# Conditioned token mixing, quantised gated feed-forward, convolution, and fp8 output projection

A Trainium2 kernel in raw Bass, and a series of changes to it. Each change is traced through the code, then its result is given.

The kernel takes 2048 tokens in four tiles of 512: the tensor engine mixes each tile and multiplies it with dequantised gate, up and down weights plus low-rank terms over 11 chunks, while the scalar, vector and pool engines evict, activate and add. SP stores each of the sixteen groups to `turned` as it finishes and, from the last tile on, loads them back rearranged into `xt`, a ring of eight. The tensor engine's `convolve(g)` writes group g into bank `g % 4` of `ps`; the scalar engine's `conv_evict` copies that bank to `t_t` and the vector engine's `conv_sum` takes its absolute maximum. The maximum sets a scale, the values are rounded to fp8 in `q_fp8`, and the result of a last matmul is added to the input from `x_nat` and stored. Each engine runs its own instruction stream, and explicit semaphore waits order all crossings.

## The inputs

The reference program's inputs, by name, type and shape:

~~~text
x: float32 [64, 32, 512]
cond_128: float32 [64, 128]
fside_S_0: float32 [32]
L0_cond_W0: float32 [128, 128]
L0_cond_b0: float32 [128]
L0_cond_W1: float32 [128, 128]
L0_cond_b1: float32 [128]
L0_cond_W2: float32 [128, 8]
L0_cond_b2: float32 [8]
L0_cond_weight: float32 [8, 32, 32, 1]
L0_cond_bias_k: float32 [8, 32]
L0_ffn_gate_q: int32 [1376, 512]
L0_ffn_gate_scale: float32 [1376]
L0_ffn_gate_A: float32 [512, 32]
L0_ffn_gate_B: float32 [32, 1376]
L0_ffn_up_q: int32 [1376, 512]
L0_ffn_up_scale: float32 [1376]
L0_ffn_up_A: float32 [512, 32]
L0_ffn_up_B: float32 [32, 1376]
L0_ffn_down_q: int32 [512, 1376]
L0_ffn_down_scale: float32 [512]
L0_ffn_down_A: float32 [1376, 32]
L0_ffn_down_B: float32 [32, 512]
L1_cond_weight: float32 [32, 8, 9]
L1_cond_c_weight: float32 [32, 128]
L1_ffn_weight: float32 [512, 512]
~~~

## The kernel

This version passes the check below. Parts that the changes do not touch are left out, as marked.

~~~python
from contextlib import ExitStack
from concourse import mybir
F32 = mybir.dt.float32
F32R = mybir.dt.float32r
BF16 = mybir.dt.bfloat16
I32 = mybir.dt.int32
ACT = mybir.ActivationFunctionType
ALU = mybir.AluOpType
AX_X = mybir.AxisListType.X
P = 128
B, S, H = 64, 32, 512
TOKENS = B * S
I = 1376
R = 32
EXPERTS = 8
TAPS, PAD = 9, 4
CONV_GROUPS = 4
Q_ZERO, Q_STEP, LR_SCALE = 7.5, 0.005, 0.02
FP8_MAX, AMAX_MIN = 448.0, 1e-12
HC = H // P
IC = -(-I // P)
GROUPS = TOKENS // P
GB = P // S
TILE = 512
TILES = TOKENS // TILE
TG = TILE // P
PHASES = H // P
SHIFTS = 3
CG = S // CONV_GROUPS
STEPS = (1,) + (2,) * (GROUPS // 2 - 1) + (1,)
RING = 8
OUTS = 4
WARM = (4, 2, 1, 6, 1, 2)
LRC = R * I // P
MIX_BANK, BIAS_BANK = 5, 4
FIRST_BANK = (6, 3, 7, MIX_BANK)
EARLY = 6
XT = 8
CONV_BANKS = 4
CONV_AFTER = (3, 3, 2, 8)
LATE = GROUPS - TG
LOADS = ((8, 11), (11, 13), (13, 14), (14, 15))
CONV_FROM = tuple(sum(CONV_AFTER[:j]) for j in range(TG))
XMAX, WMAX = GROUPS, GROUPS + 2
W_SPREAD = 5
W_EACH = 3
W_STEPS = 4
ROUND_SCALE, ROUND_MIN = 2.0 ** 20, 1.5 * 2.0 ** 14
COND_WIDTHS = (B, P, P, EXPERTS, 1, 1, EXPERTS)
COND_AT = tuple(sum(COND_WIDTHS[:n]) for n in range(len(COND_WIDTHS)))
COND_COLS = sum(COND_WIDTHS)
OB = P // S
def width(ic):
    return min(P, I - ic * P)
def build(nc, x, cond_pack, cond_w, bias_k, gate_q, up_q, gate_s, up_s,
          lr_a, lr_b, down_q, down_s, down_a, down_b, conv_w, ctx_w, fside, ffn_w,
          batch_mask, ident_in, sel_in, turned, bias_row, lr_b_rows, out):
    with ExitStack() as ctx:
        def sb(name, shape, dt, stack=ctx):
            return stack.enter_context(nc.sbuf_tensor(name, shape, dt))
        def sem(name):
            return ctx.enter_context(nc.semaphore(name))
        ps = ctx.enter_context(nc.psum_tensor("ps", [P, 8, 512], F32))
        x_nat = sb("x_nat", [P, GROUPS, H], F32)
        conv_wt = sb("conv_wt", [P, SHIFTS, P], F32)
        ctx_rhs = sb("ctx_rhs", [P, GB, S], F32R)
        ctx_pick = sb("ctx_pick", [P, GROUPS], F32R)
        mix_kept = sb("mix_kept", [P, H], F32)
        diag = sb("diag", [P, P], F32)
# ... lines 70 to 82 left out
        agg_b = sb("agg_b", [P, TOKENS], F32)
        mix = sb("mix", [P, GROUPS, P], F32)
        a_buf = sb("a_buf", [P, 2, TILE], F32)
        b_buf = sb("b_buf", [P, 2, TILE], F32)
# ... lines 87 to 111 left out
        stage_sel = sb("stage_sel", [P, P], F32, early)
        stage_mask = sb("stage_mask", [P, GB + GROUPS], F32, early)
        stage_side = sb("stage_side", [P, S], F32, early)
        stage_ctx_w = sb("stage_ctx_w", [P, S], F32, early)
        used = 4 * (COND_COLS + 2 * B + 3 * EXPERTS + B + 6 + S + S // OB * P + TILE + HC * 2 * R + P
                    + GB + GROUPS + S + S)
        pad_h = sb("pad_h", [P, (4 * IC * TILE - used) // 4 + 32], F32, early)
        stage_lr_b = sb("stage_lr_b", [P, 2, LRC], F32, early)
# ... lines 120 to 139 left out
        def plain(ap):
            return ap.bitcast(F32)
# ... lines 142 to 153 left out
        sel_w_in = sem("sel_w_in")
        x_in = [sem(f"x_in{t}") for t in range(TILES)]
        lr_in = sem("lr_in")
        lrb_in = sem("lrb_in")
# ... lines 158 to 200 left out
        x2_ready, x2_last = sem("x2_ready"), sem("x2_last")
        stored, stored_late = sem("stored"), [sem(f"stored_late{j}") for j in range(TG)]
        xt_in = [sem(f"xt_in{n}") for n in range(XT)]
        xt_zero = sem("xt_zero")
        conv_mm, z_ready = sem("conv_mm"), sem("z_ready")
        amax_ready = sem("amax_ready")
        wmax, w_diag, w_row_mm, w_steps = sem("wmax"), sem("w_diag"), sem("w_row_mm"), sem("w_steps")
        xmax, x_diag, x_row_mm, x_steps = sem("xmax"), sem("x_diag"), sem("x_row_mm"), sem("x_steps")
# ... lines 209 to 218 left out
        def slot_width(n):
            kind, ic = slots[n]
            return H if kind == "down" else HC * width(ic)
        def slot(n):
            return x_nat[:, GROUPS - RING + n % RING, 0:slot_width(n)].bitcast(I32)
        def slot_dram(n):
            kind, ic = slots[n]
            a = {"gate": gate_q, "up": up_q, "down": down_q}[kind]
            return a[:, H * ic:H * ic + slot_width(n)]
        def slot_weights(n):
            kind, ic = slots[n]
            w = {"gate": gate_w[:], "up": up_w[:], "down": down_w[:].rearrange("p c n -> p (c n)")}[kind]
            return w[:, H * ic:H * ic + slot_width(n)]
        def bank(ic, n):
            return 4 * (ic % 2) + n
# ... lines 234 to 238 left out
        def by_chunk(ap, k):
            return ap[:, 0:k * H].rearrange("p (c q) -> p c q", c=HC)
        def fused(g):
            return g % 4 != 3
        def evicted_before(g, by_act):
            return sum(fused(e) == by_act for e in range(g))
        def wait_evicted(engine, g):
            if fused(g):
                engine.wait_ge(o_act, evicted_before(g + 1, True))
            else:
                engine.wait_ge(o_dve, evicted_before(g + 1, False))
        def wait_o_free(engine, n, g):
            if n >= OUTS and g == steps[n][0]:
                engine.wait_ge(out_done[n % OUTS], 16 * (n // OUTS))
        def o_rows(n, g):
            j = g - steps[n][0]
            return o_buf[:, n % OUTS, j * H:(j + 1) * H]
        def x_tile(dram, t):
            return dram[t * TILE:(t + 1) * TILE, :].rearrange("(g p) h -> p g h", p=P)
        def mix_cells(src, q, b, g0, g1):
            cells = src[q * S:(q + 1) * S, :].rearrange("p (o g b) -> p b g o", g=GROUPS, b=GB)[:, b, g0:g1]
            blocks = mix[b * S:(b + 1) * S, g0:g1, b * S:(b + 1) * S].rearrange("p g (o q) -> p q g o", q=OB)[:, q]
            return blocks, cells
# ... lines 262 to 264 left out
        def _(sp):
# ... lines 266 to 270 left out
            def load_slot(n):
                if n >= RING:
                    sp.wait_ge(q_ready, n - RING + 1)
                sp.dma_start(slot(n), slot_dram(n)).then_inc(q_in[n % RING], 16)
            sp.dma_start(stage_lr_b[:].rearrange("p m n -> p (m n)"), lr_b).then_inc(lrb_in, 16)
            load_slot(0)
            sp.dma_start(x_nat[:, 0:TG, :], x_tile(x, 0)).then_inc(x_in[0], 16)
            for n in range(1, 4):
                load_slot(n)
# ... lines 280 to 301 left out
            for n in range(RING, 2 * IC):
                load_slot(n)
            sp.dma_start(x_nat[:, TG:2 * TG, :], x_tile(x, 1)).then_inc(x_in[1], 16)
            for n in range(2 * IC, 3 * IC):
                load_slot(n)
            sp.wait_ge(q_ready, 3 * IC)
            for t in range(2, TILES):
                sp.dma_start(x_nat[:, t * TG:(t + 1) * TG, :], x_tile(x, t)).then_inc(x_in[t], 16)
            def store(g):
                if g == GROUPS - 1:
                    sp.wait_ge(x2_last, 1)
                else:
                    sp.wait_ge(x2_ready, g + 1)
                sp.dma_start(turned[g], x_nat[:, g, :]).then_inc(stored if g < LATE else stored_late[g - LATE], 16)
            def load(g):
                if g < LATE:
                    sp.wait_ge(stored, 16 * LATE)
                else:
                    sp.wait_ge(stored_late[g - LATE], 16)
                if g < XT:
                    sp.wait_ge(q_mm, 2 * TILES * IC)
                    sp.wait_ge(xt_zero, XT)
                else:
                    sp.wait_ge(conv_mm, g - XT + 1)
                sp.dma_start(xt[g % XT][:, :, 1:P + 1],
                             turned[g].rearrange("(b c) (k n) -> (c k) b n", b=GB, n=P)
                             ).then_inc(xt_in[g % XT], 16)
            for g in range((TILES - 1) * TG):
                if g == (TILES - 1) * TG - 1:
                    sp.wait_ge(cond_mm, TILES * HC)
                    sp.dma_start(ffn_f, ffn_w).then_inc(ffn_in, 16)
                store(g)
            for g in range(XT):
                load(g)
            for j in range(TG):
                for g in range(*LOADS[j]):
                    load(g)
                store(LATE + j)
            for g in range(LOADS[-1][1], GROUPS):
                load(g)
            for n, (g, k) in enumerate(steps):
                for e in range(g, g + k):
                    wait_evicted(sp, e)
                sp.dma_start(out[g * P:(g + k) * P, :].rearrange("(k p) h -> p k h", p=P),
                             o_buf[:, n % OUTS, 0:k * H].rearrange("p (k h) -> p k h", k=k)
                             ).then_inc(out_done[n % OUTS], 16)
            for n in range(OUTS):
                sp.wait_ge(out_done[n], 16 * len(range(n, len(steps), OUTS)))
        @block.tensor
        def _(pe):
            mm = nc.tensor.matmul
            def keep_clock(n):
                for _ in range(n):
                    mm(ps[:, 7, :], warm_ones[:, 0:P], warm_ones[:], start=True, stop=True)
            pe.wait_ge(const_set, 2)
            keep_clock(WARM[0])
            pe.wait_ge(cond_in, 16)
            mm(ps[:, 0, 0:B], w0_sb, cond_sb, start=True, stop=True).then_inc(h0_mm, 1)
            keep_clock(WARM[1])
            pe.wait_ge(h0_act, 1)
            mm(ps[:, 1, 0:B], w1_sb, h0[:], start=True, stop=True).then_inc(h1_mm, 1)
            keep_clock(WARM[2])
            pe.wait_ge(h1_act, 1)
            mm(ps[0:B, 2, 0:EXPERTS], h1[:], w2_sb, start=True, stop=True).then_inc(logit_mm, 1)
            keep_clock(WARM[3])
            pe.wait_ge(soft, 4)
            pe.wait_ge(lr_in, 2 * 16)
            nc.tensor.transpose(ps[0:EXPERTS, 3, 0:B], att[:], ident[0:B, 0:B]).then_inc(att_tr, 1)
            pe.wait_ge(att_ready, 1)
# ... lines 371 to 379 left out
            def condition(t):
                pe.wait_ge(x_in[t], 16)
                for c in range(HC):
                    to = FIRST_BANK[c] if t == 0 else c
                    if to == MIX_BANK:
                        pe.wait_ge(mix_saved, 1)
                    for g in range(t * TG, (t + 1) * TG):
                        last = mm(ps[:, to, (g % TG) * P:(g % TG + 1) * P], x_nat[:, g, c * P:(c + 1) * P],
                                  mix[:, g, :], start=True, stop=True)
                    last.then_inc(cond_mm, 1)
            def down_repeat(t):
                pe.wait_ge(pd_hi_ready, t + 1)
                pe.wait_ge(pd_lo_ready, t + 1)
                mm(ps[:, 7, :], sel[:], pd[:], start=True, stop=True).then_inc(seld_mm, 1)
            def down_low_rank(t, j):
                if j == 0:
                    pe.wait_ge(t4d_hi_ready, t + 1)
                    pe.wait_ge(t4d_lo_ready, t + 1)
                mm(ps[:, 6 + j % 2, :], t4d[:, j * P:(j + 1) * P], down_b4[:],
                   start=True, stop=True).then_inc(down_l_mm, 1)
            def down(t, j):
# ... lines 401 to 404 left out
                if j >= 2:
                    pe.wait_ge(y_ready, t * TG + j - 1)
                for ic in range(IC):
                    k = width(ic)
                    if j == 0:
                        pe.wait_ge(h_lo_ready, t * IC + ic + 1)
                        if t == 0:
                            pe.wait_ge(q_ready, 2 * IC + ic + 1)
                    if j == 1 and ic == 3:
                        down_repeat(t)
                    if j == 1 and ic == 8:
                        down_low_rank(t, 0)
                    for part in (h_hi, h_lo):
                        first, end = ic == 0 and part is h_hi, ic == IC - 1 and part is h_lo
                        if j == 0:
                            low = mm(ps[0:2 * R, 6, :], down_a_w[0:k, ic].rearrange("p m r -> p (m r)"),
# ... lines 421 to 426 left out
                if j > 0:
                    down_low_rank(t, j)
            def quantised_chunk(t, ic, m, c):
                if t == 0 and c == 0:
                    pe.wait_ge(q_ready, 2 * ic + m + 1)
                w = (gate_w, up_w)[m]
                k = width(ic)
                for part in (x1_hi, x1_lo):
                    last = mm(ps[0:k, bank(ic, 2 * m), :], w[:, H * ic + c * k:H * ic + (c + 1) * k],
                              part[:, c, :], start=c == 0 and part is x1_hi, stop=c == HC - 1 and part is x1_lo)
                if c == HC - 1:
                    last.then_inc(q_mm, 1)
            def quantised(t, ic, m):
                for c in range(HC):
                    quantised_chunk(t, ic, m, c)
            def low_rank(t, ic, m):
                mm(ps[0:width(ic), bank(ic, 2 * m + 1), :], lr_b4[:, m, ic * P:ic * P + width(ic)], t4[m],
                   start=True, stop=True).then_inc(l_mm, 1)
            def spread(diagonal, to, mm_sem):
                pe.wait_ge(diagonal, 1)
                mm(ps[:, to, 0:P], ones[:], diag[:], start=True, stop=True).then_inc(mm_sem, 1)
            def convolve(g):
                pe.wait_ge(xt_in[g % XT], 16 * (g // XT + 1))
                if g == 0:
                    pe.wait_ge(conv_in, 4 * 16)
                    pe.wait_ge(ctx_ready, 2)
                    pe.wait_ge(u_ready, TILES * IC)
                if g >= CONV_BANKS:
                    pe.wait_ge(z_ready, g - CONV_BANKS + 1)
                    pe.wait_ge(amax_ready, g - CONV_BANKS + 1)
                to = ps[:, g % CONV_BANKS, :]
                for b in range(GB):
                    for k in range(SHIFTS):
                        mm(to[:, b * P:(b + 1) * P], xt[g % XT][:, b, k:k + P], conv_wt[:, k],
                           start=b == 0 and k == 0, stop=False)
                mm(to.rearrange("p (b f o) -> p b f o", b=GB, f=PHASES), ctx_pick[:, g:g + 1].to_broadcast([P, P]),
                   ctx_rhs[:].unsqueeze(2).to_broadcast([P, GB, PHASES, S]),
                   start=False, stop=True).then_inc(conv_mm, 1)
            keep_clock(WARM[5])
            pe.wait_ge(mix_ready, 2)
            condition(0)
            def context():
                pe.wait_ge(conv_in, 4 * 16)
                for m in range(2):
                    last = mm(ps[m * B:(m + 1) * B, 3, 0:S], cond_sb, stage_ctx_w[:], start=True, stop=True)
                last.then_inc(ctx_mm, 1)
            for t in range(TILES):
                if t == 0:
                    pe.wait_ge(lra_ready, 1)
                    pe.wait_ge(aggb_ready, 1)
                    pe.wait_ge(row_ready, 1)
                for c in range(HC):
                    pe.wait_ge(x1_hi_ready, t * HC + c + 1)
                    pe.wait_ge(x1_lo_ready, t * HC + c + 1)
                    for part in (x1_hi, x1_lo):
                        last = mm(ps[:, bank(0, 1), :], lr_a_w[:, c].rearrange("p m v r -> p (m v r)"),
                                  part[:, c, :], start=c == 0 and part is x1_hi,
                                  stop=c == HC - 1 and part is x1_lo)
                    if c == HC - 1:
                        last.then_inc(p_mm, 1)
# ... lines 487 to 498 left out
                if t > 0:
                    pe.wait_ge(y_ready, t * TG)
                for m in range(2):
                    mm(ps[:, bank(1, 2 * m + 1), :], sel[:], pa[m], start=True, stop=True).then_inc(sel_mm, 1)
# ... lines 503 to 506 left out
                for m in range(2):
# ... lines 508 to 510 left out
                    pe.wait_ge(t4_lo_ready, 2 * t + m + 1)
                    if t == 0 and m == 1:
                        pe.wait_ge(ctx_sum, 1)
                    low_rank(t, 0, m)
                low_rank(t, 1, 0)
                low_rank(t, 1, 1)
                for ic in range(2, IC):
                    for m in range(2):
                        pe.wait_ge((g_ready, u_ready)[m], t * IC + ic - 1)
                        if t == TILES - 1 and ic == W_SPREAD and m == 0:
                            spread(w_diag, bank(ic, 1), w_row_mm)
                        if t > 0 or ic > 2 or m > 0:
                            quantised(t, ic, m)
                        if t == TILES - 1 and ic == W_SPREAD and m == 0:
                            pe.wait_ge(w_steps, 1)
                        low_rank(t, ic, m)
                for j in range(TG):
                    down(t, j)
                    if t + 1 < TILES and j == TG - 2:
                        if t == 0:
                            pe.wait_ge(mix_rest, OB * GB)
                        condition(t + 1)
                    if t == TILES - 1:
                        for n in range(CONV_AFTER[j]):
                            convolve(CONV_FROM[j] + n)
            spread(x_diag, 6, x_row_mm)
            pe.wait_ge(wq_step, W_STEPS * HC)
            def add_input(g):
                if g >= 8:
                    wait_evicted(pe, g - 8)
                mm(ps[:, g % 8, :], diag[:], x_nat[:, g, :], start=True, stop=False)
            pe.wait_ge(x_scale_ready, 6)
            pe.wait_ge(x2_ready, GROUPS - 1)
            pe.wait_ge(x2_last, 1)
            if fused(0):
                add_input(0)
            for n, (g0, k) in enumerate(steps):
                pe.wait_ge(q_fp8_ready, n + 1)
                for g in range(g0, g0 + k):
                    if not fused(g) and g >= 8:
                        wait_evicted(pe, g - 8)
                    for c in range(HC):
                        last = mm(ps[:, g % 8, :], by_chunk(q_fp8[:, n % 2], k)[:, c, (g - g0) * P:(g - g0 + 1) * P],
                                  ffn_q[:, c * H:(c + 1) * H], start=c == 0 and not fused(g), stop=c == HC - 1)
                    last.then_inc(ffn_mm, 1)
                for g in range(g0 + k, min(g0 + k + 2, GROUPS)):
                    if n + 1 < len(steps) and g < steps[n + 1][0] + steps[n + 1][1] and fused(g):
                        add_input(g)
        @block.scalar
        def _(act):
            copy, activation = ACT.Copy, nc.scalar.activation
            def load_table(n, func):
                activation(stat[:, 3 + n:4 + n], ones[0:B, 0:1], func)
            act.wait_ge(const_set, 1)
            load_table(0, ACT.Gelu)
            act.wait_ge(cond_in, 16)
            act.wait_ge(h0_mm, 1)
            activation(h0[:], ps[:, 0, 0:B], ACT.Gelu, bias=b0_sb).then_inc(h0_act, 1)
            act.wait_ge(h1_mm, 1)
            activation(h1[:], ps[:, 1, 0:B], ACT.Gelu, bias=b1_sb).then_inc(h1_act, 1)
            load_table(1, ACT.Exp)
            act.wait_ge(soft, 2)
            activation(probs[:], logits[:], ACT.Exp, bias=stat[:, 0:1], accum_out=stat[:, 1:2]).then_inc(exp_done, 1)
            load_table(2, ACT.Silu)
# ... lines 575 to 580 left out
            for q in range(2, OB):
                for b in range(GB):
                    last = activation(*mix_cells(ps[:, MIX_BANK, :], q, b, 0, TG), copy)
            last.then_inc(mix_ready, 1)
            def split_high(t, c):
                act.wait_ge(xs_ready, t * HC + c + 1)
                activation(x1_hi[:, c, :], split_buf[c], copy).then_inc(x1_hi_ready, 1)
            def split_mixed(t):
                for c in range(HC):
                    split_high(t, c)
            def x_a_high(t):
                act.wait_ge(p_mm, t + 1)
                for m, rows in enumerate(high_rows):
                    activation(pa[m][rows], ps[rows, bank(0, 1), :], copy, scale=LR_SCALE).then_inc(p_hi_ready, 1)
# ... lines 595 to 602 left out
            def spread_rest(q):
                act.wait_ge(mix_saved, 1)
                for b in range(GB):
                    activation(*mix_cells(mix_kept[:], q, b, TG, GROUPS), copy).then_inc(mix_rest, 1)
            def down_weights_high():
                act.wait_ge(down_in, 3 * 16)
                activation(down_a_w[:, :, 0, :], stage_down_a[:], copy).then_inc(down_hi, 1)
                activation(down_b4[:], stage_down_b[:], copy).then_inc(down_hi, 1)
            def repeated_high(t):
                for m in range(2):
                    act.wait_ge(sel_mm, 2 * t + m + 1)
                    activation(t4[m], ps[:, bank(1, 2 * m + 1), :], copy).then_inc(t4_hi_ready, 1)
            def convolution_high():
                act.wait_ge(conv_in, 4 * 16)
                activation(ctx_pick[:], stage_mask[:, GB:], copy).then_inc(ctx_ready, 1)
                act.wait_ge(ctx_full, 1)
                activation(ctx_rhs[:].rearrange("p b o -> p (b o)"), y_buf[:, 1, 0:P], copy).then_inc(ctx_hi, 1)
            def down_parts_high(t):
                act.wait_ge(pd_mm, t + 1)
                activation(pd[0:2 * R, :], ps[0:2 * R, 6, :], copy, scale=LR_SCALE).then_inc(pd_hi_ready, 1)
            def down_high(t):
                act.wait_ge(seld_mm, t + 1)
                activation(t4d[:], ps[:, 7, :], copy).then_inc(t4d_hi_ready, 1)
            def h_high(t, ic):
                n = t * IC + ic
                act.wait_ge(h_ready, n + 1)
                k = width(ic)
                activation(h_hi[0:k, ic, :], a_buf[0:k, ic % 2, :], copy).then_inc(h_hi_ready, 1)
            def conv_evict(g):
                act.wait_ge(conv_mm, g + 1)
                if g == 0:
                    act.wait_ge(q_mm, 2 * TILES * IC)
                activation(t_t[:, :, g * P:(g + 1) * P].rearrange("p f (b o) -> p b f o", b=GB),
                           ps[:, g % CONV_BANKS, :].rearrange("p (b f o) -> p b f o", b=GB, f=PHASES),
                           copy).then_inc(z_ready, 1)
            for t in range(TILES):
                if t > 0:
                    x_a_high(t)
                else:
                    act.wait_ge(scale_ready, 2)
                for ic in range(IC):
                    n = t * IC + ic
                    k = width(ic)
                    act.wait_ge(q_mm, 2 * n + 1)
                    if ic >= 2:
                        act.wait_ge(h_lo_ready, n - 1)
                    activation(a_buf[0:k, ic % 2, :], ps[0:k, bank(ic, 0), :], copy,
                               scale=gate_sc[0:k, ic:ic + 1]).then_inc(ag_ready, 1)
                    act.wait_ge(q_mm, 2 * n + 2)
                    activation(b_buf[0:k, ic % 2, :], ps[0:k, bank(ic, 2), :], copy,
                               scale=up_sc[0:k, ic:ic + 1]).then_inc(au_ready, 1)
                    if ic == 0:
                        repeated_high(t)
                    if t == 0 and ic == 2:
                        down_weights_high()
                    if ic >= 1:
                        h_high(t, ic - 1)
                    if ic == 3 and t == 0:
                        convolution_high()
                    act.wait_ge(g_ready, n + 1)
                    activation(a_buf[0:k, ic % 2, :], a_buf[0:k, ic % 2, :], ACT.Silu).then_inc(silu_ready, 1)
                    if t == 0 and 4 <= ic < 4 + OB:
                        spread_rest(ic - 4)
                    if t == TILES - 1 and W_SPREAD <= ic < W_SPREAD + HC:
                        c = ic - W_SPREAD
                        if c == 0:
# ... lines 669 to 674 left out
                down_parts_high(t)
                for j in range(TG):
                    if j == 0 and t < TILES - 1:
                        down_high(t)
                    if j == 2 and t < TILES - 1:
                        split_mixed(t + 1)
                    if t == TILES - 1:
                        first, end = CONV_FROM[j], CONV_FROM[j] + CONV_AFTER[j]
                        before = (CONV_AFTER[0], 1, 1, 0)[j]
                        for g in range(first, first + before):
                            conv_evict(g)
# ... lines 686 to 689 left out
            def magnitude(n, g, k):
                if n >= 2:
                    act.wait_ge(m_ready, n - 1)
                activation(by_chunk(v16[:, n % 2], k), t_t[:, :, g * P:(g + k) * P], ACT.Abs,
                           scale=x_round).then_inc(v_ready, 1)
            def evict(n, g0, k):
                for g in range(g0, g0 + k):
                    wait_o_free(act, n, g)
                    if fused(g):
                        act.wait_ge(ffn_mm, g + 1)
                        activation(o_rows(n, g), ps[:, g % 8, :], copy, scale=out_scale).then_inc(o_act, 1)
# ... lines 701 to 710 left out
        def _(pool):
# ... lines 712 to 715 left out
            nc.gpsimd.dma_start(agg_b[:, TILE:], bias_row.rearrange("b o -> (b o)")[TILE:].partition_broadcast(P)
                                ).then_inc(row_in, 16)
            for t in range(TILES):
                for ic in range(IC):
                    n = t * IC + ic
                    k = width(ic)
                    pool.wait_ge(h_hi_ready, n + 1)
                    nc.gpsimd.tensor_tensor(h_lo[0:k, ic, :], a_buf[0:k, ic % 2, :], plain(h_hi[0:k, ic, :]),
                                            ALU.subtract).then_inc(h_lo_ready, 1)
                for j in range(TG if t + 1 < TILES else TG - 1):
                    n = t * TG + j
                    pool.wait_ge(y_ready, n + 1)
                    nc.gpsimd.tensor_tensor(x_nat[:, n, :], y_buf[:, j % 2, :], x_nat[:, n, :],
                                            ALU.add).then_inc(x2_ready, 1)
        @block.vector
        def _(dve):
# ... lines 732 to 759 left out
            for q in range(2):
                for b in range(GB):
                    last = v.tensor_copy(*mix_cells(ps[:, MIX_BANK, :], q, b, 0, TG))
            last.then_inc(mix_ready, 1)
            def convert(n):
                dve.wait_ge(q_in[n % RING], 16 * (n // RING + 1))
                v.tensor_scalar(slot_weights(n), slot(n), Q_ZERO, None, ALU.subtract).then_inc(q_ready, 1)
            def split_mixed(t):
                for c in range(HC):
                    dve.wait_ge(cond_mm, t * HC + c + 1)
                    v.tensor_tensor(split_buf[c], ps[:, FIRST_BANK[c] if t == 0 else c, :], agg_b[:, t * TILE:(t + 1) * TILE],
                                    ALU.add).then_inc(xs_ready, 1)
                    if c == 0 and t == 0:
                        convert(2)
                    if c > 0:
                        split_low(t, c - 1)
                split_low(t, HC - 1)
            def split_low(t, c):
                dve.wait_ge(x1_hi_ready, t * HC + c + 1)
                v.tensor_tensor(x1_lo[:, c, :], split_buf[c], plain(x1_hi[:, c, :]),
                                ALU.subtract).then_inc(x1_lo_ready, 1)
            def x_a_low(t):
                for m in range(2):
                    dve.wait_ge(p_hi_ready, 2 * t + m + 1)
                    v.scalar_tensor_tensor(pa[m][low_rows[m]], ps[high_rows[m], bank(0, 1), :], LR_SCALE,
                                           plain(pa[m][high_rows[m]]), ALU.mult, ALU.subtract).then_inc(p_lo_ready, 1)
# ... lines 786 to 804 left out
            def down_a_low():
                dve.wait_ge(down_hi, 1)
                v.tensor_tensor(down_a_w[:, :, 1, :], stage_down_a[:], plain(down_a_w[:, :, 0, :]), ALU.subtract)
                dve.wait_ge(down_in, 3 * 16)
                v.tensor_scalar(down_sb[:], down_sb[:], Q_STEP, None, ALU.mult)
            def down_b_low():
                dve.wait_ge(down_hi, 2)
                for q in (1, 3):
                    rows = slice(q * S, (q + 1) * S)
                    last = v.tensor_tensor(down_b4[rows, :], stage_down_b[rows, :], plain(down_b4[rows, :]),
                                           ALU.subtract)
                last.then_inc(down_ready, 1)
            def convolution_low():
                dve.wait_ge(ctx_hi, 1)
                low = ctx_rhs[B:P].rearrange("p b o -> p (b o)")
                v.tensor_tensor(low, y_buf[B:P, 1, 0:P], plain(low), ALU.subtract).then_inc(ctx_ready, 1)
            def down_scaled(t, j):
                n = t * TG + j
                dve.wait_ge(down_mm, n + 1)
                if n >= 2:
                    dve.wait_ge(x2_ready, n - 1)
                v.tensor_tensor(y_buf[:, j % 2, :], ps[:, 4 + j % 2, :], down_sb[:], ALU.mult).then_inc(yq_ready, 1)
            def down_parts_low(t):
                dve.wait_ge(pd_hi_ready, t + 1)
                v.scalar_tensor_tensor(pd[2 * R:P, :], ps[0:2 * R, 6, :], LR_SCALE, plain(pd[0:2 * R, :]), ALU.mult,
                                       ALU.subtract).then_inc(pd_lo_ready, 1)
            def down_low(t):
                dve.wait_ge(t4d_hi_ready, t + 1)
                v.tensor_tensor(t4d[64:P, :], ps[64:P, 7, :], plain(t4d[64:P, :]), ALU.subtract).then_inc(
                    t4d_lo_ready, 1)
            def down_sum(t, j):
                n = t * TG + j
                dve.wait_ge(down_l_mm, n + 1)
                dve.wait_ge(yq_ready, n + 1)
                v.tensor_tensor(y_buf[:, j % 2, :], ps[:, 6 + j % 2, :], y_buf[:, j % 2, :],
                                ALU.add).then_inc(y_ready, 1)
            def diagonal(col, largest, done):
                dve.wait_ge(largest, 1)
                v.tensor_scalar(diag[:], ident[:], amax[:, col:col + 1], None, ALU.mult).then_inc(done, 1)
# ... lines 844 to 851 left out
            def weight_max(c):
                dve.wait_ge(ffn_in, 16)
                v.tensor_reduce(amax[:, WMAX + c:WMAX + c + 1], ffn_f[:, c * H:(c + 1) * H], AX_X, ALU.max,
                                apply_absolute_value=True).then_inc(wmax_part, 1)
            def weight_largest():
                dve.wait_ge(wmax_part, HC)
                v.tensor_reduce(amax[:, XMAX + 1:XMAX + 2], amax[:, WMAX:WMAX + HC], AX_X, ALU.max).then_inc(wmax, 1)
                diagonal(XMAX + 1, wmax, w_diag)
            def weight_scale():
                scale_from(w_row_mm, bank(W_SPREAD, 1), w_max, w_inv, w_steps)
                v.tensor_scalar(w_scale, w_inv, FP8_MAX, None, ALU.mult).then_inc(w_steps, 1)
                v.tensor_scalar(w_round, w_inv, FP8_MAX, ROUND_SCALE, ALU.mult,
                                ALU.mult).then_inc(w_steps, 1)
                dve.wait_ge(w_steps, 5)
            def round_weight(n):
                c = n // W_STEPS
                w = ffn_f[:, c * H:(c + 1) * H]
                if n > 0:
                    dve.wait_ge(wq_step, n)
                if n % W_STEPS == 0:
                    dve.wait_ge(w_abs, c + 1)
                    v.tensor_scalar(w_m16, w_abs16, ROUND_MIN, None, ALU.max).then_inc(wq_step, 1)
                elif n % W_STEPS == 1:
                    v.scalar_tensor_tensor(w_plus, w, w_scale, w_m16, ALU.mult, ALU.add).then_inc(wq_step, 1)
                elif n % W_STEPS == 2:
                    v.tensor_tensor(w_m16, w_plus, w_m16, ALU.subtract).then_inc(wq_step, 1)
                else:
                    v.tensor_scalar(ffn_q[:, c * H:(c + 1) * H], w_m16, FP8_MAX, -FP8_MAX, ALU.min,
                                    ALU.max).then_inc(wq_step, 1)
            def conv_sum(g):
                dve.wait_ge(conv_mm, g + 1)
                dve.wait_ge(z_ready, g + 1)
                v.tensor_reduce(amax[:, g:g + 1], ps[:, g % CONV_BANKS, :], AX_X, ALU.max,
                                apply_absolute_value=True).then_inc(amax_ready, 1)
            for t in range(TILES):
                if t > 0:
                    x_a_low(t)
                for m in range(2):
                    dve.wait_ge(t4_hi_ready, 2 * t + m + 1)
                    v.tensor_tensor(t4[m][64:P], ps[64:P, bank(1, 2 * m + 1), :], plain(t4[m][64:P]),
                                    ALU.subtract).then_inc(t4_lo_ready, 1)
                for ic in range(IC):
                    n = t * IC + ic
                    k = width(ic)
                    a, b = a_buf[0:k, ic % 2, :], b_buf[0:k, ic % 2, :]
                    if t == 0 and ic == 3:
                        down_a_low()
                    if t == 0 and ic == 4:
                        down_b_low()
                    if t == 0 and ic == 5:
                        convolution_low()
                    if t == 0:
                        for later in range(EARLY + 2 * ic, EARLY + 2 * ic + 2):
                            convert(later)
                    dve.wait_ge(ag_ready, n + 1)
                    dve.wait_ge(l_mm, 2 * n + 1)
                    v.tensor_tensor(a, ps[0:k, bank(ic, 1), :], a, ALU.add).then_inc(g_ready, 1)
                    dve.wait_ge(au_ready, n + 1)
                    dve.wait_ge(l_mm, 2 * n + 2)
                    v.tensor_tensor(b, ps[0:k, bank(ic, 3), :], b, ALU.add).then_inc(u_ready, 1)
                    dve.wait_ge(silu_ready, n + 1)
                    dve.wait_ge(u_ready, n + 1)
                    v.tensor_tensor(a, a, b, ALU.mult).then_inc(h_ready, 1)
                    if t == TILES - 1:
                        if ic in (1, 2):
                            weight_max(2 * ic - 2)
# ... lines 918 to 922 left out
                        if ic >= W_SPREAD:
                            first = W_EACH * (ic - W_SPREAD)
                            for n in range(first, min(first + W_EACH, W_STEPS * HC)):
                                round_weight(n)
                if t == 0:
                    for later in range(EARLY + 2 * IC, 3 * IC):
                        convert(later)
                if t == TILES - 1:
                    dve.wait_ge(q_mm, 2 * TILES * IC)
                    for n in range(XT):
                        for at in (0, P + 1):
                            last = v.memset(xt[n][:, :, at:at + 1], 0.0)
                        last.then_inc(xt_zero, 1)
                down_parts_low(t)
                for j in range(TG):
                    down_scaled(t, j)
                    if j == 0:
                        if t == 0:
                            dve.wait_ge(row_in, 16)
                        if t == TILES - 1:
                            for n in range(CONV_AFTER[0]):
                                conv_sum(n)
                        down_low(t)
                    down_sum(t, j)
                    if j == 2 and t + 1 < TILES:
                        split_mixed(t + 1)
                    if t == TILES - 1 and 0 < j < TG - 1:
                        for n in range(CONV_AFTER[j]):
                            conv_sum(CONV_FROM[j] + n)
            n = GROUPS - 1
            dve.wait_ge(y_ready, n + 1)
            v.tensor_tensor(x_nat[:, n, :], y_buf[:, n % 2, :], x_nat[:, n, :], ALU.add).then_inc(x2_last, 1)
            for g in range(CONV_FROM[-1], GROUPS):
                conv_sum(g)
            dve.wait_ge(amax_ready, GROUPS)
            v.tensor_reduce(amax[:, XMAX:XMAX + 1], amax[:, 0:XMAX], AX_X, ALU.max).then_inc(xmax, 1)
            diagonal(XMAX, xmax, x_diag)
# ... lines 960 to 971 left out
            def round_from(n, g, k):
                dve.wait_ge(v_ready, n + 1)
                if n >= 2:
                    dve.wait_ge(q_fp8_ready, n - 1)
                v.tensor_scalar(m16[:, n % 2, 0:k * H], v16[:, n % 2, 0:k * H], ROUND_MIN, None,
                                ALU.max).then_inc(m_ready, 1)
            def add_round(n, g, k):
                dve.wait_ge(m_ready, n + 1)
                v.scalar_tensor_tensor(by_chunk(v_plus[:, n % 2], k), t_t[:, :, g * P:(g + k) * P], x_scale,
                                       by_chunk(m16[:, n % 2], k), ALU.mult, ALU.add).then_inc(v_plus_ready, 1)
            def subtract(n, g, k):
                dve.wait_ge(v_plus_ready, n + 1)
                if n >= 2:
                    dve.wait_ge(ffn_mm, steps[n - 1][0])
                v.tensor_tensor(q_fp8[:, n % 2, 0:k * H], v_plus[:, n % 2, 0:k * H], m16[:, n % 2, 0:k * H],
                                ALU.subtract).then_inc(q_fp8_ready, 1)
            def output(n, g0, k):
                for g in range(g0, g0 + k):
                    wait_o_free(dve, n, g)
                    if not fused(g):
                        dve.wait_ge(ffn_mm, g + 1)
                        v.scalar_tensor_tensor(o_rows(n, g), ps[:, g % 8, :], out_scale, x_nat[:, g, :],
                                               ALU.mult, ALU.add).then_inc(o_dve, 1)
# ... lines 995 to 1004 left out
def kernel(x, cond_128, fside_S_0, L0_cond_W0, L0_cond_b0, L0_cond_W1, L0_cond_b1, L0_cond_W2, L0_cond_b2,
# ... lines 1006 to 1013 left out
    def chunked(w):
        w = a(w).T[order].reshape(HC, P, I)
        return np.concatenate([w[:, :, ic * P:ic * P + width(ic)].transpose(1, 0, 2).reshape(P, -1)
                               for ic in range(IC)], axis=1)
    def by_chunk(w):
        w = a(w)
        w = np.concatenate([w, np.zeros((IC * P - I,) + w.shape[1:], w.dtype)])
        return w.reshape(IC, P, -1).transpose(1, 0, 2).reshape(P, -1)
    def broadcast(w, n):
        return np.broadcast_to(a(w)[None, :], (n, len(w)))
# ... lines 1024 to 1038 left out
    row = np.arange(P)[:, None] % B
    batch_mask = np.concatenate([row % GB == np.arange(GB), row // GB == np.arange(GROUPS)],
                                axis=1).astype(np.float32)
    sel = (np.arange(P)[:, None] % R == np.arange(P)[None, :] % R).astype(np.float32)
    arrays = {
# ... lines 1044 to 1050 left out
        "down_a": by_chunk(L0_ffn_down_A), "down_b": np.tile(a(L0_ffn_down_B)[:, order], (4, 1)),
# ... lines 1052 to 1058 left out
    aps = [nc.dram_tensor(k, v.shape, mybir.dt.from_np(v.dtype), kind="ExternalInput").ap()
           for k, v in arrays.items()]
    out = nc.dram_tensor("out", (TOKENS, H), F32, kind="ExternalOutput").ap()
    turned = nc.dram_tensor("turned", (GROUPS, P, H), F32, kind="Internal").ap()
    bias_row = nc.dram_tensor("bias_row", (B, S), F32, kind="Internal").ap()
    lr_b_rows = nc.dram_tensor("lr_b_rows", (2, 2, R, I), F32, kind="Internal").ap()
# ... lines 1065 to 1070 left out
~~~

## The check

Each version is built for the chip and then run in the instruction-level simulator with its race detector on. The run must end, and the outputs must be finite and agree with the reference within bounds. A version can fail by a data race (a PSUM bank conflict among them), a semaphore race, a deadlock, NaN or inf, wrong values, a read of memory that it has not written, or a refusal by the build. The simulator fills memory that was never written with NaN and refuses most reads of bytes that still belong to an earlier tile.

## Change 1, to the kernel above

This one passes the check and is taken as given; a later change starts from it.

~~~diff
--- before.py
+++ after.py
@@ -453,7 +453,6 @@
                     pe.wait_ge(u_ready, TILES * IC)
                 if g >= CONV_BANKS:
                     pe.wait_ge(z_ready, g - CONV_BANKS + 1)
-                    pe.wait_ge(amax_ready, g - CONV_BANKS + 1)
                 to = ps[:, g % CONV_BANKS, :]
                 for b in range(GB):
                     for k in range(SHIFTS):
@@ -542,6 +541,7 @@
             pe.wait_ge(x_scale_ready, 6)
             pe.wait_ge(x2_ready, GROUPS - 1)
             pe.wait_ge(x2_last, 1)
+            pe.wait_ge(z_ready, GROUPS)
             if fused(0):
                 add_input(0)
             for n, (g0, k) in enumerate(steps):
@@ -630,6 +630,7 @@
                 activation(h_hi[0:k, ic, :], a_buf[0:k, ic % 2, :], copy).then_inc(h_hi_ready, 1)
             def conv_evict(g):
                 act.wait_ge(conv_mm, g + 1)
+                act.wait_ge(amax_ready, g + 1)
                 if g == 0:
                     act.wait_ge(q_mm, 2 * TILES * IC)
                 activation(t_t[:, :, g * P:(g + 1) * P].rearrange("p f (b o) -> p b f o", b=GB),
@@ -880,7 +881,6 @@
                                     ALU.max).then_inc(wq_step, 1)
             def conv_sum(g):
                 dve.wait_ge(conv_mm, g + 1)
-                dve.wait_ge(z_ready, g + 1)
                 v.tensor_reduce(amax[:, g:g + 1], ps[:, g % CONV_BANKS, :], AX_X, ALU.max,
                                 apply_absolute_value=True).then_inc(amax_ready, 1)
             for t in range(TILES):
~~~

## Change 2, on top of change 1

~~~diff
--- before.py
+++ after.py
@@ -541,7 +541,6 @@
             pe.wait_ge(x_scale_ready, 6)
             pe.wait_ge(x2_ready, GROUPS - 1)
             pe.wait_ge(x2_last, 1)
-            pe.wait_ge(z_ready, GROUPS)
             if fused(0):
                 add_input(0)
             for n, (g0, k) in enumerate(steps):
~~~

The change removes the tensor engine's wait for `z_ready` at `GROUPS` ahead of `add_input(0)`. Two things are to be checked: whether the remaining waits place `add_input(0)` after the last `conv_evict` read of bank 0 of `ps`, and whether the wait on `q_fp8_ready` places later writes to banks 1 to 3 after their last `conv_evict` reads.

`conv_evict(12)` is the last `conv_evict` read of bank 0, since 12 % 4 = 0. The tensor engine's highest `z_ready` request is in `convolve(15)`, for 15 − 4 + 1 = 12, which covers evictions 0 to 11 only. `fused(0)` is true, so `add_input(0)` writes bank 0 next. Ahead of it stand `x_diag`, `wq_step`, `x_scale_ready`, `x2_ready` and `x2_last`. `x_diag` follows `dve.wait_ge(amax_ready, GROUPS)`, and `x_scale_ready` the scale of that maximum; but `conv_sum` waits only for `conv_mm`, and `conv_evict(12)` comes after `amax_ready` reaches 13, not before. The other three count weight rounding and residual adds. Nothing places the matmul after that eviction.

Banks 1 to 3 are first written after `pe.wait_ge(q_fp8_ready, n + 1)` with n = 0. That count comes through `subtract`, `add_round` and `round_from` from `v_ready`, raised by `magnitude`, which the scalar engine runs after its tile loop with the evictions, in a FIFO queue. Those banks are ordered; the scalar read and tensor write of bank 0 race.

Verdict: it fails with a data race.

Result: the version failed with a data race.

~~~text
PsumBankConflict: PSUM bank conflict (core 0): PE WRITE(ps) and the earlier Activation READ(ps) both use PSUM bank 0, partitions 0-31, and nothing orders them: the earlier instruction is Activation instruction #272 and engine PE is only synchronized with Activation instructions through #271. Two engines may not access one 2048-byte PSUM bank within the same 32-partition quadrant at the same time, reads included and whether or not their bytes overlap (here partitions 0-127 on Activation and 0-127 on PE): the bank is one single-ported RAM per partition and the hardware does not arbitrate. On trn2 the NEFF runs to completion and NRT reports TRAINIUM_NC_ERROR_TYPE_PSUM_COLLISION (NRT_EXEC_COMPLETED_WITH_ERR, code 1004), a colliding read can return corrupted data and a colliding Activation or DVE write is mostly dropped; measured for every pairing of a PE write, an Activation read or write and a DVE read or write in one block, clean across quadrants and across banks. Order the two with a semaphore wait, or put them on different banks. (neuron-cc's scheduler fences such pairs, in a pass concourse does not run; Tile serializes the accesses to each PSUM bank.)
[cut]
~~~

## Change 3, to the kernel above

~~~diff
--- before.py
+++ after.py
@@ -880,7 +880,6 @@
                                     ALU.max).then_inc(wq_step, 1)
             def conv_sum(g):
                 dve.wait_ge(conv_mm, g + 1)
-                dve.wait_ge(z_ready, g + 1)
                 v.tensor_reduce(amax[:, g:g + 1], ps[:, g % CONV_BANKS, :], AX_X, ALU.max,
                                 apply_absolute_value=True).then_inc(amax_ready, 1)
             for t in range(TILES):
~~~

The change removes the wait on `z_ready` from `conv_sum`, leaving its wait on `conv_mm`. Two things are to be checked: whether `conv_evict(g)` and `conv_sum(g)` are kept from accessing the same bank of `ps` at once, and whether `add_input(0)` writes bank 0 only after the last `conv_evict` read of it.

`conv_evict(0)` reads bank 0 after `act.wait_ge(conv_mm, g + 1)` and, at g = 0, `q_mm` at 88. `conv_sum(0)` reads the same bank after `dve.wait_ge(conv_mm, g + 1)`. Both waits ask for 1, and the last matmul of `convolve(0)` satisfies both. Neither function waits for the other's semaphore: `z_ready` and `amax_ready` are taken up by `convolve(g)` four groups later, and `amax_ready` again ahead of the final maximum. So the scalar copy and the vector reduce of one bank, over all 128 partitions, are unordered. The Trainium skill's page on PSUM counts a ScalarE read against a VectorE read in one bank and quadrant as a collision, with wrong data for the readers. Bank 0 at g = 0 is the first such pair.

`add_input(0)` holds a second fault. The chain through `amax_ready` at 16 and `x_diag` rests on reduces, which no longer stand behind their groups' evictions, and `convolve(15)` asks for `z_ready` at 12. `conv_evict(12)`, the last `conv_evict` read of bank 0, is therefore unordered with that write. It comes after all sixteen convolutions, so the race at group 0 is met first.

Verdict: it fails with a data race.

Result: the version failed with a data race.

~~~text
PsumBankConflict: PSUM bank conflict (core 0): Activation READ(ps) and the earlier DVE READ(ps) both use PSUM bank 0, partitions 0-31, and nothing orders them: the earlier instruction is DVE instruction #317 and engine Activation is only synchronized with DVE instructions through #314. Two engines may not access one 2048-byte PSUM bank within the same 32-partition quadrant at the same time, reads included and whether or not their bytes overlap (here partitions 0-127 on DVE and 0-127 on Activation): the bank is one single-ported RAM per partition and the hardware does not arbitrate. On trn2 the NEFF runs to completion and NRT reports TRAINIUM_NC_ERROR_TYPE_PSUM_COLLISION (NRT_EXEC_COMPLETED_WITH_ERR, code 1004), a colliding read can return corrupted data and a colliding Activation or DVE write is mostly dropped; measured for every pairing of a PE write, an Activation read or write and a DVE read or write in one block, clean across quadrants and across banks. Order the two with a semaphore wait, or put them on different banks. (neuron-cc's scheduler fences such pairs, in a pass concourse does not run; Tile serializes the accesses to each PSUM bank.)
[cut]
~~~

## Change 4, to the kernel above

~~~diff
--- before.py
+++ after.py
@@ -334,11 +334,12 @@
             for g in range(XT):
                 load(g)
             for j in range(TG):
-                for g in range(*LOADS[j]):
+                for g in range(CONV_FROM[j] + XT, min(CONV_FROM[j] + CONV_AFTER[j] + XT, GROUPS)):
+                    if j == TG - 1 and g == GROUPS - 3:
+                        store(GROUPS - 1)
                     load(g)
-                store(LATE + j)
-            for g in range(LOADS[-1][1], GROUPS):
-                load(g)
+                if j < TG - 1:
+                    store((TILES - 1) * TG + j)
             for n, (g, k) in enumerate(steps):
                 for e in range(g, g + k):
                     wait_evicted(sp, e)
~~~

The change derives the later `load` ranges from `CONV_FROM` and `CONV_AFTER`, moves `store(GROUPS - 1)` inside the last range's loop, and drops the trailing load loop. Two things are to be checked: whether each late group's `store` is issued before its `load` waits on `stored_late`, and whether the range for `j == TG - 1` contains `GROUPS - 3`, so that `store(GROUPS - 1)` is issued.

`CONV_FROM` is (0, 3, 6, 8), `CONV_AFTER` is (3, 3, 2, 8) and `XT` is 8, so the load ranges are 8–10, 11–13, 14–15 and an empty one. SP issues in program order, and `store((TILES - 1) * TG + j)` is store 12 + j after each range with j below 3. For j = 0, loads 8 to 10 are followed by `store(12)`. For j = 1, `load(11)` and `load(12)` pass, the latter on `stored_late[0]`. `load(13)` then runs `sp.wait_ge(stored_late[g - LATE], 16)` with index 1. That count comes from `store(13)`, which SP issues only after this range. SP waits at 0 for a DMA behind its own wait.

The range for j = 3 is `range(16, 16)`, because `min` caps 24 at `GROUPS`. `GROUPS - 3` is 13 and never appears there, so `store(15)` is never issued, and `load(15)` could never pass `stored_late[3]`. That second fault lies beyond `load(13)`, so it is not reached. `convolve(13)` needs `xt_in[5]` at 32, has 16, and the tensor engine parks as well: a deadlock.

Verdict: it deadlocks.

Result: the version deadlocked.

~~~text
DeadlockException: Deadlock detected!
simulate(): machine quiescent with 12 timeline(s) still parked — deadlock:
  Core 0: SP waits for an instruction of its own.
  Core 0: SP is stuck at I-213 (EventSemaphore, just before kernel.py:326): stored_late1 (Sem195) is 0 and must be >= 16. SP I-216 (DMACopy, kernel.py:315) would add 16, but comes 2 instructions after this wait, on the same engine.
  Core 0: PL is stuck at I-3955 (EventSemaphore, just after kernel.py:729): barrier_Pool_Activation_PE_DVE_SP_gather (Sem96) is 0 and must be >= 4. ACT I-3946 (Drain, just after kernel.py:701) would add 1, but comes 30 instructions after I-2818, where ACT is stuck; 3 more instructions would add to it.
  Core 0: PE is stuck at I-2112 (EventSemaphore, just before kernel.py:461): xt_in5 (Sem203) is 16 and must be >= 32. 
~~~
